# A change to a kernel

A Trainium2 kernel in raw Bass. Each change is traced through the code before it is run; then its result is given, and at the end why.

## The inputs

The reference program's inputs, by name, type and shape:

~~~text
L0_attn_x: float32 [2, 1024, 512]
L0_attn_Wqkv: float32 [512, 384]
L0_attn_bqkv: float32 [384]
L0_attn_Wo: float32 [128, 512]
L0_attn_bo: float32 [512]
L0_ffn_gate_qweight: int32 [64, 1376]
L0_ffn_gate_scales: float32 [4, 1376]
L0_ffn_gate_qzeros: int32 [4, 172]
L0_ffn_gate_g_idx: int32 [512]
L0_ffn_up_qweight: int32 [64, 1376]
L0_ffn_up_scales: float32 [4, 1376]
L0_ffn_up_qzeros: int32 [4, 172]
L0_ffn_up_g_idx: int32 [512]
L0_ffn_down_qweight: int32 [172, 512]
L0_ffn_down_scales: float32 [10, 512]
L0_ffn_down_qzeros: int32 [10, 64]
L0_ffn_down_g_idx: int32 [1376]
~~~

## The kernel

This version passes the check below. Parts that the changes do not touch are left out, as marked.

~~~python
from contextlib import ExitStack
import numpy as np
import concourse.bass as bass
from concourse import mybir
F32 = mybir.dt.float32
F32R = mybir.dt.float32r
BF16 = mybir.dt.bfloat16
I32 = mybir.dt.int32
ALU = mybir.AluOpType
ACT = mybir.ActivationFunctionType
AX_X = mybir.AxisListType.X
P = 128
TOKENS, HID, INTER = 2048, 512, 1376
PACK, BITS, GROUP = 8, 4, 128
ROWS = 512
ROUNDS = TOKENS // ROWS
RT = ROWS // P
KT = HID // P
NT = -(-INTER // P)
GK, GD = HID // GROUP, INTER // GROUP
HEAD = HID // 4
SEQ = 1024
QT = SEQ // P
EPS = 1e-5
SCALE = float(np.float32(1.0) / np.sqrt(np.float32(HEAD)))
PASSES = ((0, 0), (0, 1), (1, 0))
UNITS = 3 * NT
QSLOTS = 6
ITEM_QKV = UNITS
ITEM_O = UNITS + KT
ITEM_FFN = (0, UNITS + KT + 1)
Z_ROW = 32
FOLD = 64
D_TILES = 6
D_COLS = D_TILES * P
D_FROM = INTER - D_COLS
def width(i):
    return min(P, INTER - i * P)
def macaron(nc, x, w_qkv, b_qkv, w_o, b_o, packed, scales, zeros, g_idx, ident, shifts, groups, out):
    ctx = ExitStack()
    with ctx:
        at = [-(-nc.sbuf_base // 64) * 64]
        def place(name, shape, dtype, offset=None):
            size = int(np.prod(shape[1:])) * (2 if dtype == BF16 else 4)
            t = nc.alloc_sbuf_tensor_at(name, shape, dtype, offset=at[0] if offset is None else offset)
            if offset is None:
                at[0] += -(-size // 32) * 32
            return t
# ... lines 49 to 51 left out
        wd = place("wd", [P, NT, 2, HID], F32R)
        xT = place("xT", [P, 2, KT, ROWS], F32R)
        xn = place("xn", [P, RT, HID], F32)
        xres = place("xres", [P, RT, HID], F32)
        hs = place("hs", [P, 2, ROWS], F32)
        hT = place("hT", [P, 2, 2, ROWS], F32R)
        qs_at = at[0]
        qs = place("qs", [P, QSLOTS, KT, P], I32)
# ... lines 60 to 79 left out
        def scratch(name, shape, dtype):
            t = place(name, shape, dtype, free[0])
            free[0] += -(-int(np.prod(shape[1:])) * (2 if dtype == BF16 else 4) // 32) * 32
            return t
        SC = GK * INTER // P
        ZP = 16
        ZC = GK * INTER // PACK // ZP
        SP_D, SC_D = 8 * GD, HID // 8
        ZP_D, ZC_D = 4 * GD, HID // PACK // 4
# ... lines 89 to 101 left out
        def place_over(name, shape, dtype):
            t = place(name, shape, dtype, over[0])
            over[0] += int(np.prod(shape[1:])) * 4
            return t
# ... lines 106 to 109 left out
        kT = place_over("kT", [P, 2, SEQ], F32R)
        vt = place_over("vt", [P, ROWS], F32)
        v = place_over("v", [P, 2, QT, HEAD], F32R)
        pr = place_over("pr", [P, 2, SEQ], F32)
        pT = place_over("pT", [P, 2, 2, QT, 2 * P], F32R)
        oT = place_over("oT", [P, 2, 2, 2 * P], F32R)
        xT_odd = place_over("xT_odd", [P, 2, KT, ROWS], F32R)
        osb = place_over("osb", [P, 2, HID], F32)
        mx = place_over("mx", [P, QT], F32)
# ... lines 119 to 122 left out
        def x_rows(t):
            return xn_odd if isinstance(t, int) and t in (5, 7) else xn
        def x_turned(t):
            return xT_odd if isinstance(t, int) and t in (5, 7) else xT
        XN_LOADS = {6: 5, 7: 2, 8: 6}
        ps = ctx.enter_context(nc.psum_tensor("ps", [P, 8, 512], F32))
        TURN_BANK = (2, 3, 0, 1)
        Z_BANK, S_BANK, DOWN_BANK = 2, 3, 4
        def turn_bank(t, k):
            return 4 + k if isinstance(t, int) and t == 0 else TURN_BANK[k]
        PT_BANK, PV_BANK, OUT_BANK, VT_BANK = 2, 0, 1, 3
        V_BANK, Q_BANK, K_BANK = 4, 5, 6
        stream = nc.dram_tensor("stream", [2 * TOKENS, HID], F32, kind="Internal").ap()
        def sem(name):
            return ctx.enter_context(nc.semaphore(name))
# ... lines 138 to 148 left out
        s_silu, s_hhi, s_xhi, s_whi, s_qkvhi, s_exp, s_phi, s_ohi, s_out = (
            sem(n) for n in ("s_silu", "s_hhi", "s_xhi", "s_whi", "s_qkvhi", "s_exp", "s_phi", "s_ohi", "s_out"))
        s_h, s_hlo, s_xlo, s_sum, s_bn, s_var, s_ln, s_int, s_unp, s_wf, s_tab, s_oh = (
            sem(n) for n in ("s_h", "s_hlo", "s_xlo", "s_sum", "s_bn", "s_var", "s_ln", "s_int", "s_unp", "s_wf", "s_tab", "s_oh"))
        s_qkvlo, s_max, s_nmx, s_plo, s_olo, s_rinv, s_last = (
            sem(n) for n in ("s_qkvlo", "s_max", "s_nmx", "s_plo", "s_olo", "s_rinv", "s_last"))
        s_cst, s_cut, s_ohd, s_rstd, s_wlo, s_xb, s_att = (
            sem(n) for n in ("s_cst", "s_cut", "s_ohd", "s_rstd", "s_wlo", "s_xb", "s_att"))
        def by_dve(b, j):
            return b == 1 and j >= QT - 2
        def out_bank(b, j):
            return DOWN_BANK + j % 2 if by_dve(b, j) else OUT_BANK
        def f32(ap):
            return ap.bitcast(F32)
        def unit(u):
            return u % 3, u // 3
        def unit_view(u, flat):
            m, i = unit(u)
            if m == 2:
                return flat[0:width(i), :]
            return flat.rearrange("p (k c) -> p k c", k=KT)[:, :, 0:width(i)]
        def unit_weights(u, half):
            m, i = unit(u)
            if m == 2:
                return wd[0:width(i), i, half, :]
            return wgu[:, i, half, m, :, 0:width(i)]
        q_count = [0] * QSLOTS
        q_ready = {}
        for n in range(2 * UNITS):
            q_count[n % QSLOTS] += 16 * (1 if n % 3 == 2 else KT)
            q_ready[n] = q_count[n % QSLOTS]
        src_of = (x, stream[TOKENS:2 * TOKENS, :])
        dst_of = (stream[0:TOKENS, :], out)
        def row_tiles(dram, first):
            return dram[bass.ds(first, ROWS), :].rearrange("(r p) c -> p r c", p=P)
        def flat(ap, n_cols):
            return ap.rearrange("g n -> (g n)").rearrange("(p c) -> p c", c=n_cols)
        def table(eng, m, at_row=0):
            if m == 2:
                (_, _, _, parts, _, _, zb), dst, g, done = cuts[1], tab_d, GD, d_tab[3 if at_row else 2]
            else:
                (_, _, _, parts, _, _, zb), dst, g, done, at_row = cuts[0], tab_gu, GK, d_tab[m], FOLD * m
                parts, zb = parts[:, :, m * SC:(m + 1) * SC], zb[m * ZP:(m + 1) * ZP, :, :]
            for j in range(3):
                eng.dma_start(dst[at_row + j * g:at_row + (j + 1) * g, :], parts[:, j, :]).then_inc(done, 16)
            row = at_row + Z_ROW
            eng.dma_start(dst[row:row + g, :], zb.rearrange("p c j -> p (c j)")).then_inc(done, 16)
        def maker(eng, semaphore):
            made = [0]
            def step(*instructions):
                for make in instructions:
                    make().then_inc(semaphore, 1)
                    made[0] += 1
                eng.wait_ge(semaphore, made[0])
            return step
        CUT_STEPS, ZERO_STEPS = 5, PACK + 1
        def cut_scales(eng, step, sc, rest, rest2, parts, zq, zi, zb):
            step(lambda: eng.tensor_copy(parts[:, 0, :], sc))
            step(lambda: eng.tensor_tensor(out=rest, in0=sc, in1=parts[:, 0, :], op=ALU.subtract))
            step(lambda: eng.tensor_copy(parts[:, 1, :], rest))
            step(lambda: eng.tensor_tensor(out=rest2, in0=rest, in1=parts[:, 1, :], op=ALU.subtract))
            step(lambda: eng.tensor_copy(parts[:, 2, :], rest2))
        def unpack_zeros(eng, step, sc, rest, rest2, parts, zq, zi, zb):
            step(*(lambda j=j: eng.tensor_scalar(zi[:, :, j], zq, BITS * j, 15, ALU.logical_shift_right, ALU.bitwise_and)
                   for j in range(PACK)))
            step(lambda: eng.tensor_scalar(zb.rearrange("p c j -> p (c j)"), zi.rearrange("p c j -> p (c j)"),
                                           1.0, None, ALU.add))
        def clamp_and_compare(eng, step, cols, n_groups, which, dst):
            step(lambda: eng.tensor_scalar(idf[:, cols], idx[:, cols], -float(n_groups), n_groups - 1.0, ALU.max, ALU.min))
            step(lambda: eng.tensor_scalar(dst, idf[:, cols], grp[:, which + 2:which + 3], None, ALU.is_equal))
        def one_hot(eng, step, cols, which, dst):
            step(lambda: eng.scalar_tensor_tensor(out=dst, in0=idf[:, cols], scalar=grp[:, which:which + 1], in1=dst,
                                                  op0=ALU.is_equal, op1=ALU.add))
        GU_COLS, DOWN_COLS = slice(0, HID), slice(HID, HID + D_COLS)
        block = ctx.enter_context(nc.Block())
        @block.sync
        def _(sp):
            def load_round(dram, first, t):
                odd = x_rows(t) is xn_odd
                sp.wait_ge(s_turn, KT * (t - (1 if odd or t in (6, 8) else 0)) if isinstance(t, int) else KT * t)
                sp.dma_start(x_rows(t)[:, :, :], row_tiles(dram, first)).then_inc(d_xn_odd if odd else d_xn, 16)
            def load_residual(dram, first, t, slots=range(RT)):
                for r in slots:
                    row = first + r * P
                    sp.wait_ge(d_st[r], 16 * t)
                    sp.dma_start(xres[:, r, :], dram[bass.ds(row, P), :]).then_inc(d_res[r], 16)
            def load_units(phase, units):
                for u in units:
                    n = UNITS * phase + u
                    m, i = unit(u)
                    s = n % QSLOTS
                    if u >= QSLOTS:
                        sp.wait_ge(s_int, n - QSLOTS + 1)
                    kt = range(1) if m == 2 else range(KT)
                    for k in kt:
                        if m == 2:
                            rows = packed[2][i * 16:i * 16 + width(i) // PACK, :]
                            dst = unit_view(u, qs[:, s, :, :].rearrange("p k c -> p (k c)"))
                        else:
                            rows = packed[m][k * 16:(k + 1) * 16, i * P:i * P + width(i)]
                            dst = qs[:, s, k, 0:width(i)]
                        n_rows, n_cols = rows.shape
                        src = rows.rearrange("r (o c) -> r o c", o=1).to_broadcast([n_rows, PACK, n_cols])
                        sp.dma_start(dst, src).then_inc(d_q[s], 16)
            def store_round(dram, first, f):
                for r in range(RT):
                    row = first + r * P
                    count = RT * f + r + 1
                    if not isinstance(count, int):
                        count = sp.to_reg(count)
                        sp.wait_ge(s_tab, 5)
                    sp.wait_ge(s_sum, count)
                    sp.dma_start(dram[bass.ds(row, P), :], xres[:, r, :]).then_inc(d_st[r], 16)
            (sc_gu, _, _, parts_gu, zq_gu, _, zb_gu), (sc_d, _, _, parts_d, zq_d, _, zb_d) = cuts
            for m in range(2):
                sp.dma_start(sc_gu[:, m * SC:(m + 1) * SC], flat(scales[m], SC)).then_inc(d_cut_gu, 16)
            for m in range(2):
                sp.dma_start(zq_gu[m * ZP:(m + 1) * ZP, :], flat(zeros[m], ZC)).then_inc(d_cut_gu, 16)
            sp.dma_start(sc_d, flat(scales[2], SC_D)).then_inc(d_cut_d, 16)
            sp.dma_start(zq_d, flat(zeros[2], ZC_D)).then_inc(d_cut_d, 16)
            sp.dma_start(grp[:, :], groups).then_inc(d_small, 16)
            sp.dma_start(shift[:, :], shifts).then_inc(d_small, 16)
            sp.dma_start(idt[:, :], ident).then_inc(d_small, 16)
            load_units(0, [0])
            sp.wait_ge(s_tab, CUT_STEPS + ZERO_STEPS)
            table(sp, 1)
            load_units(0, [1, 2])
            sp.wait_ge(s_cut, CUT_STEPS)
            sp.wait_ge(s_tab, CUT_STEPS + 2 * ZERO_STEPS)
            table(sp, 2)
            load_units(0, [3])
            table(sp, 2, FOLD)
            def ffn(phase):
                src, dst = (x, stream[TOKENS:2 * TOKENS, :])[phase], (stream[0:TOKENS, :], out)[phase]
                t0, f0 = 8 * phase, 4 * phase
                load_round(src, ROWS, t0 + 1)
                if phase == 0:
                    for r in range(RT):
                        sp.dma_start(xres[:, r, :], src[r * P:(r + 1) * P, :]).then_inc(d_res[r], 16)
                    load_units(0, range(4, UNITS))
                else:
                    load_residual(src, 0, t0)
                    load_units(1, range(QSLOTS, UNITS))
                store_round(dst, 0, f0)
                with sp.Fori(0, ROUNDS - 2) as before:
                    c = before + 1
                    load_round(src, ROWS * (c + 1), t0 + c + 1)
                    load_residual(src, ROWS * c, t0 + c)
                    store_round(dst, ROWS * c, f0 + c)
                c = ROUNDS - 1
                if phase == 0:
                    load_round(stream, 0, t0 + ROUNDS)
                load_residual(src, ROWS * c, t0 + c)
                if phase == 0:
                    for k in range(KT):
                        item = ITEM_QKV + k
                        sp.wait_ge(s_wlo, item - 1)
                        sp.dma_start(wf[:, item % 2, 0:3 * HEAD], w_qkv[k * P:(k + 1) * P, :]).then_inc(d_wf[item % 2], 16)
                    sp.wait_ge(s_up, NT * c + 4)
                    load_round(stream, ROWS, 5)
                    sp.wait_ge(s_up, NT * c + 6)
                    sp.wait_ge(s_wlo, ITEM_O - 1)
                    sp.dma_start(wf[:, ITEM_O % 2, :], w_o).then_inc(d_wo, 16)
                    sp.dma_start(bo[:, :], b_o.rearrange("(o n) -> o n", o=1).to_broadcast([P, HID])).then_inc(d_bo, 16)
                store_round(dst, ROWS * c, f0 + c)
            ffn(0)
            for b in range(2):
                t = 4 + 2 * b
                base = 2 * ROWS * b
                if b == 0:
                    load_round(stream, base + 2 * ROWS, t + 2)
                load_residual(stream, base, t)
                if b == 0:
                    load_round(stream, base + 3 * ROWS, t + 3)
                else:
                    sp.wait_ge(s_qkv, 3 * ROUNDS)
                    load_units(1, range(QSLOTS))
                def store(j):
                    if by_dve(b, j):
                        sp.wait_ge(s_last, j - QT + 3)
                    else:
                        sp.wait_ge(s_att, QT * b + j + 1)
                    row = TOKENS + base + j * P
                    sp.dma_start(stream[row:row + P, :], xres[:, j % RT, :]).then_inc(d_st[j % RT], 16)
                store(0)
                for j in range(1, RT):
                    store(j)
                    load_residual(stream, base + ROWS, t + 1, [j - 1])
                load_residual(stream, base + ROWS, t + 1, [RT - 1])
                if b == 0:
                    load_round(stream, TOKENS, t + 4)
                for j in range(RT, QT):
                    store(j)
            ffn(1)
            for r in range(RT):
                sp.wait_ge(d_st[r], 16 * 3 * ROUNDS)
        @block.tensor
        def _(pe):
            def product(bank_ap, lhs, rhs, first, last):
                for n, (a, b) in enumerate(PASSES):
                    mm = pe.matmul(bank_ap, lhs(a), rhs(b), start=first and n == 0, stop=last and n == 2)
                return mm
            def turn(t, kts):
                for k in kts:
                    for r in range(RT):
                        mm = pe.transpose(ps[:, turn_bank(t, k), r * P:(r + 1) * P], x_rows(t)[:, r, k * P:(k + 1) * P],
                                          idt[:, :])
                    mm.then_inc(s_turn, 1)
            def gate_up(i, m, pair, kts=range(KT), by_tile=False):
                w = width(i)
                for k in kts:
                    if by_tile:
                        pe.wait_ge(s_xlo, k + 1)
                    mm = product(ps[0:w, 2 * pair + m, :], lambda h: wgu[:, i, h, m, k, 0:w], lambda h: xT[:, h, k, :],
                                 k == 0, k == KT - 1)
                if k == KT - 1:
                    mm.then_inc((s_gate, s_up)[m], 1)
            def down(i, n):
                w = width(i)
                pe.wait_ge(s_hlo, n + 1)
                for r in range(RT):
                    mm = product(ps[:, DOWN_BANK + r, :], lambda h: hT[0:w, i % 2, h, r * P:(r + 1) * P],
                                 lambda h: wd[0:w, i, h, :], i == 0, i == NT - 1)
                mm.then_inc(s_down, 1)
            def scales_zeros(phase, u):
                if u >= UNITS:
                    return
                m, i = unit(u)
                w = width(i)
                if u:
                    if phase == 0 and u in (2, 3 * D_TILES + 2):
                        if u == 2:
                            pe.wait_ge(s_oh, 4)
                        pe.wait_ge(d_tab[2 if u == 2 else 3], 64)
                    pe.wait_ge(s_wf, UNITS * phase + u)
                g = (GK, GK, GD)[m]
                row = FOLD if m == 1 or (m == 2 and i >= D_TILES) else 0
                for rows, bank in ((slice(row + Z_ROW, row + Z_ROW + g), Z_BANK), (slice(row, row + 3 * g), S_BANK)):
                    if m == 2:
                        col = i * P - (D_FROM if row else 0)
                        mm = pe.matmul(ps[0:w, bank, :], oh_d[rows, col:col + w], tab_d[rows, :], start=True, stop=True)
                    else:
                        for k in range(KT):
                            mm = pe.matmul(ps[:, bank, k * P:k * P + w], oh_gu[rows, k * P:(k + 1) * P],
                                           tab_gu[rows, i * P:i * P + w], start=True, stop=True)
                mm.then_inc(s_sz, 1)
            def ffn_round(phase, c, dequant, turn_next):
                f, t, item = 4 * phase + c, 8 * phase + c, ITEM_FFN[phase]
                if dequant and phase == 0:
                    pe.wait_ge(d_tab[1], 64)
                    scales_zeros(phase, 1)
                else:
                    pe.wait_ge(s_xlo, KT * (t + 1))
                for i in range(NT):
                    n = NT * f + i
                    pair = 0 if dequant else i % 2
                    if dequant:
                        pe.wait_ge(s_wlo, item + 3 * i + 1)
                        if i:
                            pe.wait_ge(s_h, n)
                    elif i >= 2:
                        pe.wait_ge(s_h, n - 1)
                    if dequant and i == 0:
                        for m in range(2):
                            if m:
                                pe.wait_ge(s_wlo, item + 2)
                            for half in range(2):
                                gate_up(0, m, pair, (2 * half, 2 * half + 1), by_tile=phase == 0 and m == 0)
                                scales_zeros(phase, 2 + 2 * m + half)
                        continue
                    gate_up(i, 0, pair)
                    if dequant:
                        scales_zeros(phase, 3 * i + 3)
                        pe.wait_ge(s_wlo, item + 3 * i + 2)
                    gate_up(i, 1, pair)
                    if dequant:
                        scales_zeros(phase, 3 * i + 4)
                    if i == 0:
                        continue
                    if i == NT - 1:
                        break
                    if i == 1:
                        if not dequant:
                            pe.wait_ge(s_sum, RT * f)
                        elif phase:
                            pe.wait_ge(s_last, 2)
                    if dequant:
                        pe.wait_ge(s_wlo, item + 3 * (i - 1) + 3)
                    down(i - 1, n - 1)
                    if dequant:
                        scales_zeros(phase, 3 * i + 5)
                n = NT * f + NT - 1
                if turn_next:
                    pe.wait_ge(s_ln, RT * (t + 2))
                    if dequant:
                        pe.wait_ge(s_wf, UNITS * (phase + 1))
                    else:
                        pe.wait_ge(s_h, n)
                    turn(t + 1, (0, 1))
                if dequant:
                    pe.wait_ge(s_wlo, item + UNITS)
                down(NT - 2, n - 1)
                if turn_next:
                    pe.wait_ge(s_h, n + 1)
                    turn(t + 1, (2, 3))
                down(NT - 1, n)
            def qkv_product(a, j, bank):
                src = x_turned(4 + a)
                for k in range(KT):
                    if j == 2:
                        pe.wait_ge(s_xlo, KT * (4 + a) + k + 1)
                    mm = product(ps[:, bank, :], lambda h: wq[:, h, k, j * HEAD:(j + 1) * HEAD], lambda h: src[:, h, k, :],
                                 k == 0, k == KT - 1)
                mm.then_inc(s_qkv, 1)
            def qkv(a):
                t = 4 + a
                if a == 0:
                    pe.wait_ge(s_ln, RT * (t + 2))
                    pe.wait_ge(s_xlo, KT * (t + 1))
                    turn(t + 1, range(KT))
                    pe.wait_ge(s_sum, RT * ROUNDS - 3)
                    pe.wait_ge(s_wlo, ITEM_O)
                if a % 2:
                    pe.wait_ge(s_qkvhi, 4 * (a - 1) + 1)
                if a != 2:
                    qkv_product(a, 2, V_BANK)
                if a:
                    pe.wait_ge(s_ln, RT * (t + 2))
                    turn(t + 1, (0, 1))
                else:
                    pe.wait_ge(s_sum, RT * ROUNDS)
                if a % 2:
                    pe.wait_ge(s_qkvlo, 3 * (a - 1) + 1)
                qkv_product(a, 0, Q_BANK)
                if a % 2:
                    pe.wait_ge(s_qkvlo, 3 * (a - 1) + 2)
                qkv_product(a, 1, K_BANK)
                if a:
                    turn(t + 1, (2, 3))
                pe.wait_ge(s_qkvhi, 4 * a + 1)
                pe.wait_ge(s_xlo, KT * (t + 1) + 2)
                for r in range(RT):
                    mm = pe.transpose(ps[:, VT_BANK, r * P:(r + 1) * P], vt[:, r * P:(r + 1) * P], idt[:, :])
                mm.then_inc(s_vturn, 1)
            def score(b, j):
                m = QT * b + j
                if j >= 2:
                    pe.wait_ge(s_exp, m - 1)
                for half in range(2):
                    mm = product(ps[:, 4 + 2 * (j % 2) + half, :], lambda h: qT[:, h, j * P:(j + 1) * P],
                                 lambda h: kT[:, h, half * 512:(half + 1) * 512], True, True)
                mm.then_inc(s_score, 1)
            def turn_p(b, j):
                m = QT * b + j
                pe.wait_ge(s_exp, m + 1)
                for half in range(2):
                    if j:
                        pe.wait_ge(s_plo, 2 * m + half - 1)
                    for k in range(4):
                        c = half * 4 + k
                        mm = pe.transpose(ps[:, PT_BANK + half, k * P:(k + 1) * P], pr[:, j % 2, c * P:(c + 1) * P], idt[:, :])
                    mm.then_inc(s_pturn, 1)
            def pv(b, g):
                pe.wait_ge(s_plo, 2 * QT * b + 4 * g + 4)
                if g:
                    pe.wait_ge(s_olo, 4 * b + g)
                for c in range(QT):
                    mm = product(ps[:, PV_BANK, 0:2 * P], lambda h: v[:, h, c, :], lambda h: pT[:, g % 2, h, c, :],
                                 c == 0, c == QT - 1)
                mm.then_inc(s_pv, 1)
            def project(b, j):
                g = j // 2
                pe.wait_ge(s_olo, 4 * b + g + 1)
                if j and not by_dve(b, j):
                    pe.wait_ge(s_out, QT * b + j)
                product(ps[:, out_bank(b, j), :], lambda h: oT[:, g % 2, h, (j % 2) * P:(j % 2 + 1) * P],
                        lambda h: wo[:, h, :], True, True).then_inc(s_proj, 1)
            pe.wait_ge(d_tab[0], 64)
            pe.wait_ge(s_oh, 3)
            scales_zeros(0, 0)
            pe.wait_ge(d_small, 48)
            pe.wait_ge(s_ln, RT)
            turn(0, range(KT))
            ffn_round(0, 0, True, True)
            with pe.Fori(1, ROUNDS) as c:
                ffn_round(0, c, False, True)
            for b in range(2):
                qkv(2 * b)
                qkv(2 * b + 1)
                pe.wait_ge(s_qkvlo, 3 * (2 * b + 1) + 2)
                score(b, 0)
                score(b, 1)
                pe.wait_ge(s_qkvlo, 3 * (2 * b + 2))
                pe.wait_ge(s_xlo, KT * (7 + 2 * b))
                for g in range(QT // 2):
                    turn_p(b, 2 * g)
                    if g < 3:
                        score(b, 2 * g + 2)
                    if g:
                        if g == 1:
                            pe.wait_ge(s_wlo, ITEM_O + 1)
                        project(b, 2 * g - 2)
                    turn_p(b, 2 * g + 1)
                    if g < 3:
                        score(b, 2 * g + 3)
                    if g:
                        project(b, 2 * g - 1)
                    if b and g == 3:
                        pe.wait_ge(s_plo, 4 * QT)
                        scales_zeros(1, 0)
                    pv(b, g)
                if b:
                    scales_zeros(1, 1)
                else:
                    pe.wait_ge(s_exp, QT)
                    qkv_product(2, 2, V_BANK)
                project(b, QT - 2)
                project(b, QT - 1)
                if b == 0:
                    pe.wait_ge(s_out, QT)
            pe.wait_ge(s_out, 2 * QT - 2)
            ffn_round(1, 0, True, True)
            with pe.Fori(1, ROUNDS - 1) as c:
                ffn_round(1, c, False, True)
            ffn_round(1, ROUNDS - 1, False, False)
        @block.scalar
        def _(act):
            def x_hi(t, kts=range(KT)):
                for k in kts:
                    act.wait_ge(s_turn, KT * t + k + 1)
                    act.activation(x_turned(t)[:, 0, k, :], ps[:, turn_bank(t, k), :], ACT.Copy).then_inc(s_xhi, 1)
            def w_hi(phase, u):
                if u >= UNITS:
                    return
                item = ITEM_FFN[phase] + u
                act.wait_ge(s_wf, UNITS * phase + u + 1)
                act.activation(unit_weights(u, 0), unit_view(u, wf[:, item % 2, :]), ACT.Copy).then_inc(s_whi, 1)
            def ffn_round(phase, c, dequant, turn_next, last_of_first=False):
                f, t = 4 * phase + c, 8 * phase + c
                if dequant and phase == 0:
                    w_hi(phase, 0)
                    w_hi(phase, 1)
                for i in range(NT):
# ... lines 592 to 605 left out
                    if dequant:
                        w_hi(phase, 3 * i + 4)
                        w_hi(phase, 3 * i + 5)
                    if last_of_first and 1 <= i <= KT:
                        slot = (ITEM_QKV + i - 1) % 2
                        act.wait_ge(d_wf[slot], 16 * ((i + 1) // 2))
# ... lines 612 to 633 left out
            def p_hi(b, j):
                m, g = QT * b + j, j // 2
                for half in range(2):
                    act.wait_ge(s_pturn, 2 * m + half + 1)
                    if g >= 2 and j % 2 == 0 and half == 0:
                        act.wait_ge(s_pv, 4 * b + g - 1)
                    act.activation(pT[:, g % 2, 0, 4 * half:4 * half + 4, (j % 2) * P:(j % 2 + 1) * P],
                                   ps[:, PT_BANK + half, :].rearrange("p (k c) -> p k c", k=4), ACT.Copy).then_inc(s_phi, 1)
            def exp(b, j):
                m = QT * b + j
                act.wait_ge(s_nmx, m + 1)
                if j >= 2:
                    act.wait_ge(s_pturn, 2 * m - 2)
                act.activation(pr[:, j % 2, :], ps[:, 4 + 2 * (j % 2):6 + 2 * (j % 2), :].rearrange("p a c -> p (a c)"), ACT.Exp,
                               bias=nmx[:, j:j + 1], scale=SCALE, accum_out=sums[:, j:j + 1]).then_inc(s_exp, 1)
            def scaled(b, j):
                m = QT * b + j
                act.wait_ge(s_rinv, m + 1)
                act.wait_ge(s_proj, m + 1)
                if m >= 2:
                    act.wait_ge(s_att, m - 1)
                act.activation(osb[:, j % 2, :], ps[:, OUT_BANK, :], ACT.Copy, scale=rinv[:, j:j + 1]).then_inc(s_out, 1)
            def v_bias(a):
                act.wait_ge(s_qkv, 3 * a + 1)
                act.activation(vt[:, :], ps[:, V_BANK, :], ACT.Identity, bias=bqkv[:, 2:3]).then_inc(s_qkvhi, 1)
            for b in range(2):
                for half in range(2):
                    a = 2 * b + half
                    if a == 0:
                        x_hi(5)
# ... lines 664 to 667 left out
                    for j, (dst, bank) in enumerate(((qT, Q_BANK), (kT, K_BANK))):
                        act.wait_ge(s_qkv, 3 * a + j + 2)
                        act.activation(dst[:, 0, half * ROWS:(half + 1) * ROWS], ps[:, bank, :], ACT.Identity,
                                       bias=bqkv[:, j:j + 1]).then_inc(s_qkvhi, 1)
                    if a:
                        x_hi(5 + a, (2, 3))
                    act.wait_ge(s_vturn, a + 1)
                    act.activation(v[:, 0, 4 * half:4 * half + 4, :].rearrange("p c d -> p (c d)"), ps[:, VT_BANK, :], ACT.Copy)\
                        .then_inc(s_qkvhi, 1)
                exp(b, 0)
                exp(b, 1)
                for g in range(QT // 2):
# ... lines 680 to 687 left out
                    if g:
                        scaled(b, 2 * g - 1)
                    if b and g == 3:
                        w_hi(1, 0)
                    act.wait_ge(s_pv, 4 * b + g + 1)
# ... lines 693 to 707 left out
        def _(dve):
            def ln_stats(t, tiles, n_load=None):
                if n_load is not None:
                    dve.wait_ge(d_xn_odd if x_rows(t) is xn_odd else d_xn, 16 * n_load)
                for r in tiles:
                    if isinstance(t, int) and t == 0:
                        dve.wait_ge(d_x0[r], 16)
                    dve.bn_stats(stats[:, r, :], x_rows(t)[:, r, :]).then_inc(s_bn, 1)
            def ln_var(t):
                dve.wait_ge(s_bn, RT * (t + 1))
                dve.memset(spare[:, :], 0.0)
                for r in range(RT):
                    aggr = dve.bn_aggr(mv[:, r, :], stats[:, r, :])
                aggr.then_inc(s_var, 1)
                dve.wait_ge(s_var, 2 * t + 1)
                dve.tensor_scalar(rstd[:, :], mv[:, :, 1], EPS, None, ALU.add).then_inc(s_var, 1)
            def ln_apply(t, tiles):
                dve.wait_ge(s_rstd, t + 1)
                for r in tiles:
                    dve.tensor_scalar(x_rows(t)[:, r, :], x_rows(t)[:, r, :], mv[:, r, 0:1], rstd[:, r:r + 1],
                                      ALU.subtract, ALU.mult).then_inc(s_ln, 1)
            def x_lo(t, kts=range(KT)):
                dst = x_turned(t)
                for k in kts:
                    dve.wait_ge(s_xhi, KT * t + k + 1)
                    dve.tensor_tensor(out=dst[:, 1, k, :], in0=ps[:, turn_bank(t, k), :], in1=f32(dst[:, 0, k, :]),
                                      op=ALU.subtract).then_inc(s_xlo, 1)
            def unpack(phase, u):
                if u >= UNITS:
                    return
                n = UNITS * phase + u
                s = n % QSLOTS
                dve.wait_ge(d_q[s], q_ready[n])
                flat = unit_view(u, qs[:, s, :, :].rearrange("p k c -> p (k c)"))
                dve.tensor_scalar(flat, flat, shift[0:flat.shape[0], 0:1], 15, ALU.logical_shift_right,
                                  ALU.bitwise_and).then_inc(s_unp, 1)
# ... lines 744 to 758 left out
            def ffn_round(phase, c, dequant, turn_next, last_of_first=False):
                f, t = 4 * phase + c, 8 * phase + c
                if dequant and phase == 0:
                    dequantise(phase, 1)
                    dve.wait_ge(s_ohd, 2)
                    one_hot(dve, compare, DOWN_COLS, 1, oh_d[:, :])
                for i in range(NT):
                    n = NT * f + i
                    w = width(i)
                    pair = 0 if dequant else i % 2
                    if dequant:
                        for u in (2, 3, 4) if i == 0 else (3 * i + 3,):
                            dequantise(phase, u)
                    dve.wait_ge(s_up, n + 1)
                    dve.wait_ge(s_silu, n + 1)
                    dve.tensor_tensor(out=hs[0:w, i % 2, :], in0=hs[0:w, i % 2, :], in1=ps[0:w, 2 * pair + 1, :],
                                      op=ALU.mult).then_inc(s_h, 1)
                    if dequant and i:
                        dequantise(phase, 3 * i + 4)
                    if turn_next:
                        if i in (2, 3):
                            ln_stats(t + 1, (2 * i - 4, 2 * i - 3), (c + 1 if phase == 0 else c + 7) if i == 2 else None)
                        if i == 4:
                            ln_var(t + 1)
                        if i in (5, 6):
                            ln_apply(t + 1, (2 * i - 10, 2 * i - 9))
                    if last_of_first:
                        if i in (7, 8):
                            ln_stats(5, (2 * i - 14, 2 * i - 13), 1 if i == 7 else None)
                        if i == 9:
                            ln_var(5)
                        if i == 10:
                            ln_apply(5, range(RT))
                    dve.wait_ge(s_hhi, n + 1)
                    dve.tensor_tensor(out=hT[0:w, i % 2, 1, :], in0=hs[0:w, i % 2, :], in1=f32(hT[0:w, i % 2, 0, :]),
                                      op=ALU.subtract).then_inc(s_hlo, 1)
                    if dequant:
                        dequantise(phase, 3 * i + 5)
                if turn_next:
                    x_lo(t + 1)
                dve.wait_ge(s_down, NT * (f + 1))
                for r in range(RT):
                    dve.wait_ge(d_res[r], 16 * (t + 1))
                    dve.scalar_tensor_tensor(out=xres[:, r, :], in0=ps[:, DOWN_BANK + r, :], scalar=0.5, in1=xres[:, r, :],
                                             op0=ALU.mult, op1=ALU.add).then_inc(s_sum, 1)
            dve.wait_ge(d_cut_gu, 64)
            tables = maker(dve, s_tab)
            cut_scales(dve, tables, *cuts[0])
            unpack_zeros(dve, tables, *cuts[0])
            ln_stats(0, range(RT))
            ln_var(0)
            dve.wait_ge(d_small, 48)
            dve.wait_ge(d_idx_gu, 32)
            compare = maker(dve, s_oh)
            clamp_and_compare(dve, compare, GU_COLS, GK, 0, oh_gu[:, :])
            one_hot(dve, compare, GU_COLS, 0, oh_gu[:, :])
            dve.wait_ge(d_cut_d, 32)
            unpack_zeros(dve, tables, *cuts[1])
            ln_apply(0, range(RT))
            unpack(0, 0)
            dequantise(0, 0)
            x_lo(0)
            ffn_round(0, 0, True, True)
            with dve.Fori(1, ROUNDS - 1) as c:
                ffn_round(0, c, False, True)
            ffn_round(0, ROUNDS - 1, False, True, last_of_first=True)
            def maximum(b, j):
                m = QT * b + j
                dve.wait_ge(s_score, m + 1)
                dve.reduce_max(mx[:, j:j + 1], ps[:, 4 + 2 * (j % 2):6 + 2 * (j % 2), :].rearrange("p a c -> p (a c)"), AX_X)\
                    .then_inc(s_max, 1)
                dve.wait_ge(s_max, m + 1)
                dve.tensor_scalar(nmx[:, j:j + 1], mx[:, j:j + 1], -SCALE, None, ALU.mult).then_inc(s_nmx, 1)
            def p_lo(b, j):
                m, g = QT * b + j, j // 2
                for half in range(2):
                    dve.wait_ge(s_phi, 2 * m + half + 1)
                    at_ = (slice(4 * half, 4 * half + 4), slice((j % 2) * P, (j % 2 + 1) * P))
                    dve.tensor_tensor(out=pT[:, g % 2, 1, at_[0], at_[1]],
                                      in0=ps[:, PT_BANK + half, :].rearrange("p (k c) -> p k c", k=4),
                                      in1=f32(pT[:, g % 2, 0, at_[0], at_[1]]), op=ALU.subtract).then_inc(s_plo, 1)
            def inverse(b, j):
                dve.wait_ge(s_exp, QT * b + j + 1)
                dve.reciprocal(rinv[:, j:j + 1], sums[:, j:j + 1]).then_inc(s_rinv, 1)
            def total(b, j):
                m = QT * b + j
                dve.wait_ge(s_rinv, m + 1)
                dve.wait_ge(s_proj, m + 1)
                dve.wait_ge(s_xb, m + 1)
                dve.scalar_tensor_tensor(out=xres[:, j % RT, :], in0=ps[:, out_bank(b, j), :], scalar=rinv[:, j:j + 1],
                                         in1=xres[:, j % RT, :], op0=ALU.mult, op1=ALU.add).then_inc(s_last, 1)
            def qk_lo(a, j, dst, bank):
                dve.wait_ge(s_qkvhi, 4 * a + j + 2)
                cols = slice(a % 2 * ROWS, (a % 2 + 1) * ROWS)
                dve.scalar_tensor_tensor(out=dst[:, 1, cols], in0=ps[:, bank, :], scalar=bqkv[:, j:j + 1],
                                         in1=f32(dst[:, 0, cols]), op0=ALU.add, op1=ALU.subtract).then_inc(s_qkvlo, 1)
            for b in range(2):
                for half in range(2):
                    a = 2 * b + half
                    t = 6 + a if a < 3 else None
                    x_lo(5 + a, (0, 1) if a else range(KT))
                    qk_lo(a, 0, qT, Q_BANK)
                    if t:
                        ln_stats(t, range(RT), XN_LOADS[t])
                    qk_lo(a, 1, kT, K_BANK)
                    if a:
                        x_lo(5 + a, (2, 3))
                    dve.wait_ge(s_qkvhi, 4 * a + 4)
                    rows_ = slice(4 * half, 4 * half + 4)
                    dve.tensor_tensor(out=v[:, 1, rows_, :].rearrange("p c d -> p (c d)"), in0=ps[:, VT_BANK, :],
                                      in1=f32(v[:, 0, rows_, :]).rearrange("p c d -> p (c d)"), op=ALU.subtract)\
                        .then_inc(s_qkvlo, 1)
                    if t and half == 0:
                        ln_var(t)
                        ln_apply(t, range(RT))
                maximum(b, 0)
                maximum(b, 1)
                for g in range(QT // 2):
                    p_lo(b, 2 * g)
                    if g < 3:
                        maximum(b, 2 * g + 2)
                    p_lo(b, 2 * g + 1)
                    inverse(b, 2 * g)
                    inverse(b, 2 * g + 1)
                    if g < 3:
                        maximum(b, 2 * g + 3)
                    if t and g == 1:
                        ln_var(t)
                    if b and g == 3:
                        unpack(1, 0)
                        dequantise(1, 0)
                    dve.wait_ge(s_ohi, 4 * b + g + 1)
                    dve.tensor_tensor(out=oT[:, g % 2, 1, :], in0=ps[:, PV_BANK, 0:2 * P], in1=f32(oT[:, g % 2, 0, :]),
                                      op=ALU.subtract).then_inc(s_olo, 1)
                    if t and g == 2:
                        ln_apply(t, range(RT))
                if b:
                    dequantise(1, 1)
                    total(b, QT - 2)
                    total(b, QT - 1)
            ffn_round(1, 0, True, True)
            with dve.Fori(1, ROUNDS - 1) as c:
                ffn_round(1, c, False, True)
            ffn_round(1, ROUNDS - 1, False, False)
        @block.gpsimd
        def _(pool):
            def deviation(t):
                pool.wait_ge(s_var, 2 * (t + 1))
                pool.tensor_tensor(out=rstd[:, :], in0=rstd[:, :], in1=mhalf[:, :], op=ALU.pow).then_inc(s_rstd, 1)
            def w_lo(phase, u):
                if u >= UNITS:
                    return
                item = ITEM_FFN[phase] + u
                pool.wait_ge(s_whi, item + 1)
                pool.tensor_tensor(out=unit_weights(u, 1), in0=unit_view(u, wf[:, item % 2, :]),
                                   in1=f32(unit_weights(u, 0)), op=ALU.subtract).then_inc(s_wlo, 1)
            pool.memset(mhalf[:, :], -0.5).then_inc(s_cst, 1)
            pool.wait_ge(s_cst, 1)
            pool.wait_ge(d_cut_d, 32)
            cut_scales(pool, maker(pool, s_cut), *cuts[1])
            deviation(0)
            pool.wait_ge(d_small, 48)
            pool.wait_ge(d_idx_d, 32)
            clamp_and_compare(pool, maker(pool, s_ohd), DOWN_COLS, GD, 1, oh_d[:, :])
            def ffn(phase):
                for u in range(UNITS):
                    if u == 16:
                        deviation(8 * phase + 1)
                    w_lo(phase, u)
                with pool.Fori(1, ROUNDS - 1) as c:
                    deviation(8 * phase + 1 + c)
            ffn(0)
            for k in range(KT):
                pool.wait_ge(s_whi, ITEM_QKV + k + 1)
                pool.tensor_tensor(out=wq[:, 1, k, :], in0=wf[:, (ITEM_QKV + k) % 2, 0:3 * HEAD], in1=f32(wq[:, 0, k, :]),
                                   op=ALU.subtract).then_inc(s_wlo, 1)
            deviation(4)
            deviation(5)
            pool.wait_ge(s_whi, ITEM_O + 1)
            pool.tensor_tensor(out=wo[:, 1, :], in0=wf[:, ITEM_O % 2, :], in1=f32(wo[:, 0, :]), op=ALU.subtract).then_inc(s_wlo, 1)
            pool.wait_ge(d_bo, 16)
            def add_bias(b, tiles):
                for j in tiles:
                    r = j % RT
                    pool.wait_ge(d_res[r], 16 * (5 + 2 * b + j // RT))
                    pool.tensor_tensor(out=xres[:, r, :], in0=xres[:, r, :], in1=bo[:, :], op=ALU.add).then_inc(s_xb, 1)
            def total(b, j):
                pool.wait_ge(s_out, QT * b + j + 1)
                pool.tensor_tensor(out=xres[:, j % RT, :], in0=xres[:, j % RT, :], in1=osb[:, j % 2, :], op=ALU.add)\
                    .then_inc(s_att, 1)
            for b in range(2):
                deviation(6 + 2 * b)
                add_bias(b, range(RT))
                if b == 0:
                    deviation(7)
                for j in range(QT):
                    if not by_dve(b, j):
                        pool.wait_ge(s_xb, QT * b + j + 1)
                        total(b, j)
                    if 1 <= j <= RT:
                        add_bias(b, [j - 1 + RT])
            ffn(1)
def kernel(**inputs):
    import concourse.bacc as bacc
    from concourse.bass_utils import run_bass_kernel_spmd
    nc = bacc.Bacc("TRN2", target_bir_lowering=False, num_devices=1)
    arrays = {}
    def take(name, a):
        a = np.ascontiguousarray(a)
        arrays[name] = a
        return nc.dram_tensor(name, a.shape, mybir.dt.from_np(a.dtype), kind="ExternalInput").ap()
# ... lines 970 to 975 left out
    out = nc.dram_tensor("out_0", (TOKENS, HID), F32, kind="ExternalOutput").ap()
# ... lines 977 to 984 left out
~~~

## The check

Each version is built for the chip and then run in the instruction-level simulator with its race detector on. The run must end, and the outputs must be finite and agree with the reference within bounds. A version can fail by a data race, a semaphore race, a deadlock, NaN or inf, wrong values, a read of memory that it has not written, or a refusal by the build. The simulator fills memory that was never written with NaN and refuses most reads of bytes that still belong to an earlier tile.

## Change 1, to the kernel above

~~~diff
--- before.py
+++ after.py
@@ -306,6 +306,7 @@
                         sp.dma_start(wf[:, item % 2, 0:3 * HEAD], w_qkv[k * P:(k + 1) * P, :]).then_inc(d_wf[item % 2], 16)
                     sp.wait_ge(s_up, NT * c + 4)
                     load_round(stream, ROWS, 5)
+                    load_round(stream, 2 * ROWS, 6)
                     sp.wait_ge(s_up, NT * c + 6)
                     sp.wait_ge(s_wlo, ITEM_O - 1)
                     sp.dma_start(wf[:, ITEM_O % 2, :], w_o).then_inc(d_wo, 16)
@@ -315,8 +316,6 @@
             for b in range(2):
                 t = 4 + 2 * b
                 base = 2 * ROWS * b
-                if b == 0:
-                    load_round(stream, base + 2 * ROWS, t + 2)
                 load_residual(stream, base, t)
                 if b == 0:
                     load_round(stream, base + 3 * ROWS, t + 3)
@@ -473,15 +472,13 @@
                 if a != 2:
                     qkv_product(a, 2, V_BANK)
                 if a:
+                    if a % 2:
+                        pe.wait_ge(s_qkvlo, 3 * a)
                     pe.wait_ge(s_ln, RT * (t + 2))
                     turn(t + 1, (0, 1))
                 else:
                     pe.wait_ge(s_sum, RT * ROUNDS)
-                if a % 2:
-                    pe.wait_ge(s_qkvlo, 3 * (a - 1) + 1)
                 qkv_product(a, 0, Q_BANK)
-                if a % 2:
-                    pe.wait_ge(s_qkvlo, 3 * (a - 1) + 2)
                 qkv_product(a, 1, K_BANK)
                 if a:
                     turn(t + 1, (2, 3))
@@ -857,8 +854,13 @@
                     a = 2 * b + half
                     t = 6 + a if a < 3 else None
                     x_lo(5 + a, (0, 1) if a else range(KT))
+                    if t and half == 0:
+                        ln_stats(t, range(RT), XN_LOADS[t])
+                        ln_var(t)
                     qk_lo(a, 0, qT, Q_BANK)
-                    if t:
+                    if t and half == 0:
+                        ln_apply(t, range(RT))
+                    elif t:
                         ln_stats(t, range(RT), XN_LOADS[t])
                     qk_lo(a, 1, kT, K_BANK)
                     if a:
@@ -868,9 +870,6 @@
                     dve.tensor_tensor(out=v[:, 1, rows_, :].rearrange("p c d -> p (c d)"), in0=ps[:, VT_BANK, :],
                                       in1=f32(v[:, 0, rows_, :]).rearrange("p c d -> p (c d)"), op=ALU.subtract)\
                         .then_inc(s_qkvlo, 1)
-                    if t and half == 0:
-                        ln_var(t)
-                        ln_apply(t, range(RT))
                 maximum(b, 0)
                 maximum(b, 1)
                 for g in range(QT // 2):
~~~

### Trace

1. Hunks in order, without judgement.
 - Sync, `ffn(0)` tail: adds `load_round(stream, 2 * ROWS, 6)` after the load of t=5. It touches `xn`, `d_xn`, `s_turn` and stream rows 1024 to 1535.
 - Sync, batch loop: removes the old load of t=6 at b=0.
 - Tensor, `qkv`: adds `pe.wait_ge(s_qkvlo, 3 * a)` for odd a before `turn(t + 1, (0, 1))`, and drops the waits for `3*(a-1)+1` and `3*(a-1)+2`. Banks 2, 3, 5 and 6 are concerned.
 - Vector, two hunks: for half 0, `ln_stats` and `ln_var` move before `qk_lo(a, 0)` and `ln_apply` moves between the two `qk_lo` calls. For a=1 `ln_stats(7)` stays where it was. The calls after the v subtraction go. It touches `stats`, `mv`, `rstd`, `xn`, `s_bn`, `s_var`, `s_ln`.

2. Does the moved load overwrite `xn` too early? `load_round` for t=6 is not odd and waits `KT * (6 - 1)` = 20 on `s_turn`. Each `turn` adds 4, so 20 means that t=0..4 are transposed. The only rows in `xn` then are those of t=4; they were read by `bn_stats`, rewritten by `ln_apply(4)` (`s_ln` >= 20 gates `turn(4)`) and read last by `turn(4,(2,3))`. Loads of t=5 go to `xn_odd`. The increment sits on the transpose itself, so the reads have completed. `pe.wait_ge(s_ln, RT * (t + 2))` and the `s_turn` count order every access.

3. Have stream rows 1024 to 1535 landed when read? They are stored in round c=2, the last trip of the Fori (before=1). No wait in `load_round` names `d_st`, so the order must come from the sync queue. Earlier in the tail stands `load_residual(src, ROWS * c, t0 + c)` with c=3: for each r it waits `d_st[r]` >= 48, three full stores of 16. A DMA semaphore at its full increment means that the data landed, as the Trainium skill's DMA page states (DMA: Bandwidth & Descriptors). No fourth store is issued before, so 48 cannot be met by other increments. The read is ordered.

4. Does the `d_xn` count still fit? Loads into `xn` in phase 0 are t=1, 2, 3, 4, that is 64; t=6 makes 80. `XN_LOADS[6]` is 5, giving a wait for 80. The wait for 64 by `ln_stats(4)` precedes `turn(4)`, hence precedes the new issue. For t=8 the count is 6, 96, and its load still waits `s_turn` >= 28.

5. Can the sync engine stall in a cycle? It now waits for `s_turn` 20 before it loads `w_o`, `b_o` and stores round 3.
 `turn(4,(2,3))` needs `s_h` >= 44 and `down(9)` issued, with `s_hlo` 43. Vector at i=7 needs `d_xn_odd` 16, issued one line earlier. At i=10 `ln_apply(5)` needs `s_rstd` 6, so Pool must pass the four wq subtractions and `deviation(5)`. Those need `s_whi`, fed by `d_wf` loads already issued before the new line. The multiply that gives `s_h` 44 precedes `ln_apply(5)` in any case.
 `w_o` is needed by Pool only after `deviation(5)`, and by the tensor engine at `ITEM_O + 1` in g=1. The scalar conversion of `w_o` stands in left-out lines; were it inside the scalar loop before the last SiLU, a cycle would follow. The printed lines show no such wait, so this stays open, unguessed.

6. Vector at a=0, by hand. `x_lo(5)` over four k; `ln_stats(6)` waits `d_xn` 80; `ln_var(6)` waits `s_bn` 28, writes `mv`, then waits `s_var` 13 and writes `rstd`. Could `mv` or `rstd` still be read by `ln_apply(5)`? `x_lo(5)` waits `s_xhi`, which follows `turn(5)`, which waits `s_ln` >= 24, the completions of `ln_apply(5)`. So those reads are over. `stats` was read by `bn_aggr` of t=5, completed under the `s_var` wait of 11.
 Pool then takes `s_var` 14 and raises `s_rstd` to 7; `ln_apply(6)` waits for 7 after `qk_lo(0, 0)`.

7. Can `ln_apply(6)` block now that it stands before `qk_lo(0, 1)`? Pool reaches `deviation(6)` after `s_whi` `ITEM_O + 1` and `d_bo` 16, both from transfers issued after `s_turn` 20. The printed scalar lines of a=0 wait on `s_qkv` and `s_vturn` only. The tensor engine's `qkv(0)` waits on `s_qkvhi` 1 and `s_xlo` 22, neither behind `qk_lo(0, 1)`. Nothing printed in a=0 waits for `s_qkvlo`, so no cycle appears.

8. Bank 3. `turn(6, k=1)` writes `TURN_BANK[1]` = 3, which is also `VT_BANK`, read by the scalar copy to v and the Vector subtraction for a=0. Formerly `ln_apply(6)` followed that subtraction, so `s_ln` 28 covered it; now `s_ln` can reach 28 before. The Trainium skill's PSUM page says that two engines in one bank and quadrant raise a collision. The added wait is `s_qkvlo` >= 3: the three increments of a=0 are q, k, v, all on the Vector queue, and the v one waits `s_qkvhi` 4, so the scalar read is done as well. For a=3 the value is 9, three full a's, and `turn(8)` is covered likewise. For a=2, `turn(7)` takes bank 3 after `pv(0, 3)`, which waited `s_plo` 16, all reads of banks 2 and 3 by `p_lo`.

9. The removed waits guarded banks 5 and 6. Old values for a=1 were 1 and 2, for a=3 were 7 and 8; new 3 and 9 stand before both products and exceed them. Even a never had these waits, and the two products there are untouched.
 Does the stronger wait make a cycle? `s_qkvlo` 3 needs v of a=0, hence `s_vturn` 1, issued in `qkv(0)`. It also sits behind `ln_apply(6)`, closed in step 7. Banks 0 and 1 for `turn(6,(2,3))` were last read by `x_lo(5)`, and the V product waits `s_xlo` up to 24.

10. a=2, a middle trip. `ln_stats(8)` waits `d_xn` 96; its load is issued in batch 0 after store(3) with `s_turn` 28, reached by `turn(6)`, and `d_st` 80 was waited for all four slots. Pool reaches `deviation(8)` after the totals of batch 0, which need `s_out` 8; the tensor engine starts `qkv(2)` only after `s_out` >= QT. `mv` was last read by `ln_apply(7)`, completed before `turn(7)`, before `x_lo(7)`. So `ln_apply(8)` gets `s_rstd` 9, and `qkv(3)` gets `s_qkvlo` 9.
 a=1 and a=3 keep their Vector order: `elif t` runs `ln_stats(7)` after `qk_lo(1, 0)`, and for a=3 t is None.

11. The remaining sync order at b=0: `load_residual(stream, 0, 4)` waits `d_st` 64, then t=7 reads rows 1536 on, stored in round 3. That wait still comes first.

12. Weighing. No new operand kinds and no space change appear. The riskiest new access is `turn(6, k=1)` into bank 3 with layer norm no longer behind the v subtraction; `pe.wait_ge(s_qkvlo, 3 * a)` closes it. The early read of stream is closed by the `d_st` 48 wait. What remains is the unprinted place of the scalar conversion of `w_o`, which could make a deadlock. The forecast is a pass.

Verdict before the run: it passes the check (chance of passing: 83 in 100).

### Result

The version passed the check.

## Why change 1 passed

A near version failed with a data race:

~~~text
PsumBankConflict: PSUM bank conflict (core 0): PE WRITE(ps) and the earlier DVE READ(ps) both use PSUM bank 3, partitions 0-31, and nothing orders them: the earlier instruction is DVE instruction #355 and engine PE is only synchronized with DVE instructions through #353.
Prior Instruction I-6015 : DVE TensorTensor wait:S[s_qkvhi]>=4 out=[dt.float32r@v_95_set+1024:[[2048, 128], [1, 512]]] in=[dt.float32@ps_set+1536:[[4096, 128], [1, 512]], dt.float32@v_95_set:[[2048, 128], [1, 512]]] op=AluOpType.subtract  update:S[s_qkvlo]++1
[cut]
~~~

From that version to this one:

~~~diff
--- before.py
+++ after.py
@@ -473,13 +473,11 @@
                     qkv_product(a, 2, V_BANK)
                 if a:
+                    if a % 2:
+                        pe.wait_ge(s_qkvlo, 3 * a)
                     pe.wait_ge(s_ln, RT * (t + 2))
                     turn(t + 1, (0, 1))
                 else:
                     pe.wait_ge(s_sum, RT * ROUNDS)
-                if a % 2:
-                    pe.wait_ge(s_qkvlo, 3 * (a - 1) + 1)
                 qkv_product(a, 0, Q_BANK)
-                if a % 2:
-                    pe.wait_ge(s_qkvlo, 3 * (a - 1) + 2)
                 qkv_product(a, 1, K_BANK)
                 if a:
~~~

The place that could break most easily is bank 3 at a=1. `VT_BANK` is 3 and `TURN_BANK[1]` is 3, so `turn(6, (0, 1))` writes the bank that Vector's v subtraction of a=0 reads. Before the change, `ln_apply(6)` stood after that subtraction in Vector's code, so `s_ln` at 28 also covered the read. The change moves it between the two `qk_lo` calls, and 28 can now be reached with `qk_lo(0, 1)` and the subtraction still pending.

The near version's message shows this. PE's write and the earlier DVE read `I-6015`, which waits `s_qkvhi` at 4 and adds to `s_qkvlo`, meet in bank 3. PE was synchronized through DVE instruction 353, while the read is 355. The printed order fits: the last `ln_apply(6)`, `qk_lo(0, 1)`, the subtraction. That version's `s_qkvlo` waits, 1 and 2 at a=1, stand after the turn and ask too little.

Here `pe.wait_ge(s_qkvlo, 3 * a)` precedes the turn. The value 3 counts q, k and v of a=0; the v increment itself follows `s_qkvhi` at 4, so ScalarE's copy out of bank 3 is done as well. At a=3 the value 9 does the same for a=2. The rule that two engines may not use one bank and quadrant at once is in the message and on the Trainium skill's PSUM page.

On a chip. No chip run of this version is shown, and a pass in the simulator leaves that open.

The trace in hindsight. The forecast was right, and step 8 decided it: it named bank 3, the lost cover by `s_ln` and the wait that replaces it.

Step 7 has one false clause: "The printed scalar lines of a=0 wait on `s_qkv` and `s_vturn` only". The printed `x_hi(5)` at a=0 also waits `s_turn`, at 21 to 24. Those counts come from `turn(5)`, issued before the a=0 products, so the conclusion stands.

Step 5 left open where ScalarE converts `w_o`, in left-out lines. The run ended, so no cycle arose there in the simulator. Step 7's absence of a cycle also rested partly on left-out scalar lines, and the same result bears it out.

To carry over. When a layer norm step is moved ahead of a PSUM read on the same engine queue, check whether its semaphore was also what held another engine off that bank, and whether a wait that covers that read (on the reader's own increment, or on that of a later compute instruction of its engine) now precedes the write.
